# A change to a kernel

A Trainium2 kernel in raw Bass. Each change is traced through the code before it is run; then its result is given, and at the end why.

## The inputs

From the reference program:

~~~python
kernel_name = 'mk_adj_preln_d2_adj_r2_659172'
_drawn_inputs = setup_inputs
def setup_inputs(seed: int=0):
    np.random.seed(seed)
    _w = jnp.asarray
    def _rec_inputs():
        import jax
        import jax.numpy as jnp
        _gk = jax.random.key(seed)
        x = -0.0005207 + 1.001 * jax.random.normal(jax.random.fold_in(_gk, 1), (8192, 128), jnp.float32)
        _a = jax.random.bernoulli(jax.random.fold_in(_gk, 2), 0.00195312, (8192, 8192))
        _a = jnp.logical_or(_a, jnp.swapaxes(_a, -1, -2))
        _a = jnp.logical_or(_a, jnp.eye(8192, dtype=bool))
        _af = _a.astype(jnp.float32)
        adj = _af
        return (x, adj)
    x, adj = _rec_inputs()
    def _L0_gnn_setup():
        import jax, jax.numpy as jnp
        import numpy as np
        N = 4096
        D = 128
        ALPHA = 0.2
        NEG_INF = -9000000000000000.0
        key = jax.random.key(seed)
        k1, k2, k3, k4, k5, k6 = jax.random.split(key, 6)
        inputs = jax.random.normal(k1, (N, D), dtype=jnp.float32)
        adj = (jax.random.uniform(k2, (N, N)) < 32.0 / N).astype(jnp.float32)
        adj = jnp.maximum(adj, jnp.eye(N, dtype=jnp.float32))
        cmt_weight = jax.random.uniform(k3, (N, 1), dtype=jnp.float32)
        W = jax.random.normal(k4, (D, D), dtype=jnp.float32) * (1.0 / np.sqrt(D))
        a1 = jax.random.normal(k5, (D, 1), dtype=jnp.float32) * 0.1
        a2 = jax.random.normal(k6, (D, 1), dtype=jnp.float32) * 0.1
        return {'inputs': inputs, 'adj': adj, 'cmt_weight': cmt_weight, 'W': W, 'a1': a1, 'a2': a2}
    _L0_gnn_all = _L0_gnn_setup()
    _L0_gnn_in = {k: v for k, v in _L0_gnn_all.items() if k in ('cmt_weight', 'W', 'a1', 'a2')}
    del _L0_gnn_all
    def _L1_gnn_setup():
        import jax, jax.numpy as jnp
        import numpy as np
        N = 10000
        D = 128
        F = 128
        K = F // 8
        key = jax.random.key(seed)
        k1, k2, k3, k4, k5 = jax.random.split(key, 5)
        h = jax.random.normal(k1, (N, D), dtype=jnp.float32)
        adj = jax.random.uniform(k2, (N, N), dtype=jnp.float32)
        W1 = jax.random.normal(k3, (D, K), dtype=jnp.float32) * 0.05
        W2 = jax.random.normal(k4, (K, D, F), dtype=jnp.float32) * 0.05
        b = jax.random.normal(k5, (K, F), dtype=jnp.float32) * 0.05
        return {'h': h, 'adj': adj, 'W1': W1, 'W2': W2, 'b': b}
    _L1_gnn_all = _L1_gnn_setup()
    _L1_gnn_in = {k: v for k, v in _L1_gnn_all.items() if k in ('W1', 'W2', 'b')}
    del _L1_gnn_all
    return {'x': x, 'adj': adj, 'L0_gnn_cmt_weight': _L0_gnn_in['cmt_weight'], 'L0_gnn_W': _L0_gnn_in['W'], 'L0_gnn_a1': _L0_gnn_in['a1'], 'L0_gnn_a2': _L0_gnn_in['a2'], 'L1_gnn_W1': _L1_gnn_in['W1'], 'L1_gnn_W2': _L1_gnn_in['W2'], 'L1_gnn_b': _L1_gnn_in['b']}
def setup_inputs(seed=0):
    import zlib
    import numpy as np
    out = dict(_drawn_inputs(seed))
    spreads = {}
    factors = {'L0_gnn_a1': 6.427, 'L1_gnn_b': 6.357}
    for name, (base, spread) in spreads.items():
        noise = np.random.default_rng([zlib.crc32(name.encode()), seed]).standard_normal(out[name].shape)
        drawn = base * np.exp(spread * noise) if base else spread * noise
        out[name] = jnp.asarray(drawn.astype(out[name].dtype))
    for name, factor in factors.items():
        out[name] = (out[name] * factor).astype(out[name].dtype)
    return out
~~~

## The kernel

This version passes the check below. Parts that the changes do not touch are left out, as marked.

~~~python
from contextlib import ExitStack
import concourse.bass as bass
from concourse import mybir
FP32 = mybir.dt.float32
BF16 = mybir.dt.bfloat16
FP32R = mybir.dt.float32r
U8 = mybir.dt.uint8
U16 = mybir.dt.uint16
ALU = mybir.AluOpType
ACT = mybir.ActivationFunctionType
AX = mybir.AxisListType
EPS = 1e-5
SLOPE = 0.2
EDGE = 64.0
def build(nc, x, adj, W, a1, a2, W1, W2, b, out):
    N, D = x.shape
    K = W1.shape[1]
    P = 128
    T = 8
    BLK = P * T
    NB = N // BLK
    NT = NB * T
    C = T // 2
    HB = 512
    IT = NB // 2
    HT = T // 2
    assert NB == T and BLK == 2 * HB and D == P
    adj_v = adj.rearrange("(i p t) n -> i p t n", p=P, t=T)
    x_v = x.rearrange("(i p t) f -> i p t f", p=P, t=T)
    out_v = out.rearrange("(i p t) f -> i p t f", p=P, t=T)
    zrow_d = nc.dram_tensor("zrow_d", [NT, P], FP32).ap()
    maskT_d = nc.dram_tensor("maskT_d", [NB, NB, P, C * BLK], U16).ap()
    msg_d = nc.dram_tensor("msg_d", [P, NT, 2 * D], FP32R).ap()
    keep_d = nc.dram_tensor("keep_d", [P, NT, 2 * D], FP32).ap()
    credit_d = nc.dram_tensor("credit_d", [1, P], FP32).ap()
    ctx = ExitStack()
    with ctx:
        def sb(name, shape, dt=FP32):
            return ctx.enter_context(nc.sbuf_tensor(name, shape, dt))
        def bank(name):
            return ctx.enter_context(nc.psum_tensor(name, [P, HB], FP32))
        def sem(name):
            return ctx.enter_context(nc.semaphore(name))
        adj_sb = sb("adj_sb", [P, 4, HT * BLK])
        wh_mask = sb("wh_mask", [P, NT * (D + 2) + BLK * T // 2])
        mt = sb("mt", [P, 2, C, BLK], U16)
        msgs_at = nc.sbuf_base - 4 * (NT * (D + 2) + BLK * T // 2 + C * BLK)
        msgs = nc.alloc_sbuf_tensor_at("msgs", [P, NT, 2, D], FP32R, offset=msgs_at)
        mask32 = sb("mask32", [P, 2, 2, BLK], FP32R)
        p_sb = sb("p_sb", [P, 4, BLK])
        prod = sb("prod", [P, K, D])
        zb = sb("zb", [P, 2, BLK])
        ut = sb("ut", [P, T, D + 1])
        small = sb("small", [P, HB + D])
        wcat = sb("wcat", [P, K * D + K + D])
        wx_sb = sb("wx_sb", [P, D + 2])
        a12 = sb("a12", [P, 2])
        ident = sb("ident", [P, P])
        ident16 = sb("ident16", [P, P], BF16)
        zeros16 = sb("zeros16", [P, P], BF16)
        ones = sb("ones", [P, P])
        eps = sb("eps", [P, 1])
        xt = sb("xt", [P, T, D])
        keep = sb("keep", [P, 2, 2 * D])
        msg = sb("msg", [P, 2, 2 * D], FP32R)
        msg32 = sb("msg32", [P, D])
        xn = sb("xn", [P, D])
        hT = sb("hT", [P, D])
# ... lines 69 to 74 left out
        bcol = sb("bcol", [P, NT])
        qcol = sb("qcol", [P, NT])
        zcol = sb("zcol", [P, NT])
        ext = sb("ext", [P, 2])
# ... lines 79 to 86 left out
        empty = sb("empty", [P, T])
        rden = sb("rden", [P, T])
        whx = wh_mask[:, 0:NT * (D + 2)].rearrange("p (n f) -> p n f", f=D + 2)
        wh = whx[:, :, 0:D]
        fcol = whx[:, :, D:D + 2]
        w_sb = wx_sb[:, 0:D]
        wa = wx_sb[:, D:D + 2]
        m8 = wh_mask[:, NT * (D + 2):].bitcast(U8).rearrange("p (s t n) -> p s t n", s=2, t=T)
        mtb = mt[:, :, :, :].rearrange("p s c n -> p (s c n)").bitcast(U8)\
            .rearrange("p (s c n b) -> p s c n b", s=2, c=C, b=2)
        tr_sb = small[:, 0:D]
        hrep = small[:, D:2 * D]
        zT = small[0:NT, 2 * D:3 * D]
        b_sb = small[0:K, 3 * D:4 * D]
        w1T = small[0:K, HB:HB + D]
        xn8 = p_sb[:, 0:2, :].rearrange("p s (t f) -> p s t f", f=D)
        hT4 = zb[:, :, :].rearrange("p s (g n) -> p s g n", g=2)
        zdiag = prod[:, 0:T, :]
        stat8 = p_sb[:, 3, 0:NT * 6].rearrange("p (t s) -> p t s", s=6)
        mv8 = p_sb[:, 3, NT * 6:NT * 8].rearrange("p (t s) -> p t s", s=2)
        std8 = p_sb[:, 3, NT * 8:NT * 9]
        rstd8 = p_sb[:, 3, NT * 9:NT * 10]
        masks = adj_sb[:, :, :].rearrange("p s n -> p (s n)").bitcast(U8)\
            .rearrange("p (s i c n b) -> p s i c n b", s=4, i=2, c=C, b=2)
        masks_w = adj_sb[:, :, :].rearrange("p s n -> p (s n)").bitcast(U16)\
            .rearrange("p (s i w) -> p s i w", s=4, i=2)
        keeps = p_sb[:, :, :].rearrange("p s (n f) -> p (s n) f", f=2 * D)
        yT = prod[:, :, :].rearrange("p k f -> p (k f)")
        outs = zb[:, :, :].rearrange("p s (n f) -> p (s n) f", f=D)
        mt_ps = [bank("mt_ps0"), bank("mt_ps1")]
        ot_ps = [bank("ot_ps0"), bank("ot_ps1"), bank("ot_ps2")]
        hw_ps = [bank("hw_ps0"), bank("hw_ps1")]
        u_ps = ot_ps[2]
        h_ps = bank("h_ps")
        zbf = zb[:, :, :].rearrange("p s n -> p (s n)")
        acc_ps = [*mt_ps, *ot_ps[0:2]]
        y_ps = [*hw_ps, u_ps, h_ps]
        ROW = D + 1
        GROUPS = [(0, 3), (3, 6), (6, 8)]
        NODE = h_ps[:, D:D + K]
        BIAS = h_ps[:, D + K:D + K + D]
        par_in = sem("par_in")
        w2_in = sem("w2_in")
        x_in = [sem(f"x_in{i}") for i in range(NB)]
        consts = sem("consts")
        setup_pe = sem("setup_pe")
        setup_act = sem("setup_act")
# ... lines 134 to 149 left out
        adj_in = [sem(f"adj_in{q}") for q in range(4)]
        adj_cast = [sem(f"adj_cast{q}") for q in range(4)]
        turned = sem("turned")
        evicted = sem("evicted")
        mt_stored = [sem("mt_stored0"), sem("mt_stored1")]
        p_ready = sem("p_ready")
# ... lines 156 to 196 left out
        PERIOD = 7
        ORDER = (5, 0, 1, 2, 3, 4, 6, 7)
        def on_dve(first, t, ib):
            return ib == 0 or (first and t < T * PERIOD and t % PERIOD in (1, 4))
        def dve_count(first, t, ib):
            return sum(on_dve(first, v, h) for v in range(NT) for h in range(2) if (v, h) <= (t, ib))
        def act_count(first, t, ib):
            return sum(not on_dve(first, v, h) for v in range(NT) for h in range(2) if (v, h) <= (t, ib))
        first_dve = dve_count(True, NT, 0)
        first_act = act_count(True, NT, 0)
        def ends_block(jg):
            return isinstance(jg, int) and jg == IT - 1
        def attention_loop(eng, turn, start_block=None, end_block=None, alone=False):
            def one_block(ib, finish, last):
                if start_block:
                    start_block(ib, last)
                if alone or not finish:
                    turn(ib * IT, ib, 0, finish, False)
                with eng.Fori(1 if alone or not finish else 0, IT - 1) as jg:
                    turn(ib * IT + jg, ib, jg, finish, False)
                turn(ib * IT + IT - 1, ib, IT - 1, finish, last)
                if end_block:
                    end_block(ib)
# ... lines 220 to 224 left out
        def _(sp):
            def load_adj(ib, jg, p, h):
                q = 2 * p + h
                sp.dma_start(adj_sb[:, q, :].rearrange("p (t n) -> p t n", n=BLK),
                             adj_v[bass.ds(ib, 1), :, h * HT:(h + 1) * HT,
                                   bass.ds((2 * jg + p) * BLK, BLK)].rearrange("i p t n -> (i p) t n"))\
                  .then_inc(adj_in[q], 16)
# ... lines 232 to 237 left out
            def turn(i, ib, jg, finish, last):
                for p in range(2):
                    for h in range(2):
                        q = 2 * p + h
                        if not (isinstance(i, int) and i == 0 and p == 0):
                            sp.wait_ge(adj_cast[q], i)
                            load_adj(ib, jg, p, h)
            attention_loop(sp, turn)
            for q in range(4):
                sp.wait_ge(adj_cast[q], NB * IT)
            for p in range(2):
                sp.wait_ge(mt_stored[p], 16 * 2 * IT)
            def load_messages(s):
                o = ORDER[s]
                sp.dma_start(msgs[:, o * T:(o + 1) * T, :, :].rearrange("p n c f -> p (n c f)").bitcast(FP32),
                             msg_d[:, o * T:(o + 1) * T, :].rearrange("p n f -> p (n f)").bitcast(FP32))\
                  .then_inc(msgs_in[s], 16)
            def load_masks(ii, s):
# ... lines 256 to 265 left out
                sp.dma_start(masks_w[:, q, :, :],
                             maskT_d[ORDER[s], bass.ds(2 * ii, 2), :, :].rearrange("i p w -> p i w"))\
                  .then_inc(masks_in[q], 16)
            def load_kept(ii):
                sp.wait_ge(out_ready, ii * 4 + 4)
                sp.dma_start(keeps[:, :, :], keep_d[:, bass.ds(2 * T * ii, 2 * T), :]).then_inc(keeps_in, 16)
            for s in range(4):
                load_masks(0, s)
# ... lines 274 to 287 left out
                for s in range(NB):
                    load_masks(before + 1, s)
                sp.wait_ge(kept, NT + 2)
                load_kept(before + 1)
        @block.gpsimd
        def _(pool):
            pool.sem_inc(prod_read, 1)
            pool.sem_inc(kept, 1)
            pool.memset(ident[:, :], 0.0).then_inc(consts, 1)
            pool.memset(ident16[:, :], 0.0).then_inc(consts, 1)
            pool.wait_ge(consts, 2)
            for m in (ident, ident16):
                pool.affine_select(out=m[:, :], in_=m[:, :], compare_op=ALU.not_equal, fill=1.0, base=0,
                                   pattern=[[-1, P]], channel_multiplier=1).then_inc(consts, 1)
            pool.memset(zeros16[:, :], 0.0).then_inc(consts, 1)
            pool.memset(ones[:, :], 1.0).then_inc(consts, 1)
            pool.memset(eps[:, :], EPS).then_inc(consts, 1)
            pool.wait_ge(consts, 6)
            for stored in (msg_out[1], keep_out[1]):
                pool.dma_start(credit_d, ones[0:1, :]).then_inc(stored, 16)
                pool.wait_ge(stored, 16)
            def confirm(p, count):
                pool.wait_ge(msg_out[p], 16 * count)
                pool.wait_ge(keep_out[p], 16 * count)
                pool.sem_inc(kept, 1)
            def fold(m):
                for r, n in enumerate((8, 4, 2)):
                    if r:
                        pool.wait_ge(fold_step, 3 * m + r)
                    pool.tensor_tensor(prod[:, 0:n, :], prod[:, 0:n, :], prod[:, n:2 * n, :], ALU.add)\
                        .then_inc(fold_step, 1)
                pool.wait_ge(fold_step, 3 * m + 3)
                pool.tensor_tensor(msg32[:, :], prod[:, 0, :], prod[:, 1, :], ALU.add).then_inc(prod_read, 1)
            def finish_tile(p, u, m):
                confirm(1 - p, u + 1)
                for g in range(2):
                    pool.wait_ge(hw_scaled[g], 2 * m + 3)
                fold(m)
                high, low = msg[:, p, 0:D], msg[:, p, D:2 * D]
                pool.wait_ge(prod_read, m + 2)
                pool.sem_inc(past_pool, 1)
                pool.tensor_copy(high, msg32[:, :]).then_inc(cut_step, 1)
                pool.wait_ge(cut_step, 2 * m + 1)
                pool.tensor_tensor(low, msg32[:, :], high.bitcast(FP32), ALU.subtract).then_inc(cut_step, 1)
                pool.wait_ge(cut_step, 2 * m + 2)
                pool.sem_inc(past_pool, 1)
                pool.dma_start(msg_d[:, bass.ds(m, 1), :].bitcast(FP32), msg[:, p:p + 1, :].bitcast(FP32))\
                    .then_inc(msg_out[p], 16)
                pool.wait_ge(node_copied, 2 * m + 3)
                pool.wait_ge(xn_done, m + 1)
                pool.sem_inc(past_pool, 1)
                pool.dma_start(keep_d[:, bass.ds(m, 1), :], keep[:, p:p + 1, :]).then_inc(keep_out[p], 16)
            def load_z(ib):
                pool.dma_start(zbf[:, bass.ds((ib % 2) * BLK, BLK)],
                               zrow_d[bass.ds(ib * T, T), :].rearrange("t p -> (t p)").partition_broadcast(P))\
                    .then_inc(zb_in, 16)
            pool.wait_ge(z_stored, 16)
            def start_block(ib, last):
                if not last:
                    if not (isinstance(ib, int) and ib == 0):
                        pool.wait_ge(zb_in, 16 * ib)
                    pool.wait_ge(p_ready, T * NB * ib)
                    load_z(ib + 1)
            def finish_block(ib):
                with pool.Fori(0, IT) as jg:
                    for p in range(2):
                        u = ib * IT + jg
                        finish_tile(p, u, 2 * u + p)
# ... lines 356 to 386 left out
        def _(act):
            act.dma_start(w_sb[:, :], W).then_inc(par_in, 16)
            act.dma_start(a12[:, 0:1], a1).then_inc(par_in, 16)
            act.dma_start(a12[:, 1:2], a2).then_inc(par_in, 16)
            act.dma_start(b_sb[:, :], b).then_inc(par_in, 16)
            act.dma_start(wcat[:, K * D:K * D + K], W1).then_inc(par_in, 16)
            act.sem_inc(node_copied, 1)
            act.sem_inc(hw_scaled[0], 1)
            act.sem_inc(hw_scaled[1], 1)
            act.wait_ge(consts, 7)
            act.activation(std[:, :], eps[:, :], ACT.Sqrt)
            act.sem_inc(out_stored, 32)
            def deviation(i):
                act.wait_ge(mv8_done, i + 1)
                act.activation(std8[:, T * i:T * (i + 1)], mv8[:, T * i:T * (i + 1), 1], ACT.Sqrt, bias=eps[:, :])\
                   .then_inc(std8_done, 1)
            def relu_x(i):
                for g in range(2):
                    act.wait_ge(xnT_done, 2 * i + g + 1)
                    if i >= 2:
                        act.wait_ge(wh_done, 3 * (i - 2) + 2 + g)
                    act.activation(hT4[:, i % 2, g, :], mt_ps[g][:, :], ACT.Relu,
                                   accum_out=hsum[:, 2 * i + g:2 * i + g + 1]).then_inc(hT_done, 1)
            def take_wh(i):
                for g, (t0, t1) in enumerate(GROUPS):
                    act.wait_ge(wh_done, 3 * i + g + 1)
                    act.activation(whx[:, T * i + t0:T * i + t1, :].rearrange("p t f -> p (t f)"),
                                   ot_ps[g][:, 0:(t1 - t0) * (D + 2)], ACT.Copy).then_inc(wh_copied, 1)
            def cast(q, part, count, turned_before):
                act.wait_ge(adj_in[q], 16 * count)
                act.wait_ge(turned, turned_before)
                t = q % 2 * HT + part * (HT // 2)
                ins = act.activation(m8[:, q // 2, t:t + HT // 2, :].rearrange("p t n -> p (t n)"),
                                     adj_sb[:, q, part * (HT // 2) * BLK:(part + 1) * (HT // 2) * BLK], ACT.Copy,
                                     scale=EDGE)
                if part == 1:
                    ins.then_inc(adj_cast[q], 1)
            def evict(chunk, k, p, use):
                act.wait_ge(turned, chunk + 1)
                if k == 0 and not (isinstance(use, int) and use == 0):
                    act.wait_ge(p_ready, T * (2 * use + p - 1))
                    act.wait_ge(mt_stored[p], 16 * use)
                act.activation(mt[:, p, k, :], mt_ps[k % 2][:, :].bitcast(U16), ACT.Copy).then_inc(evicted, 1)
            deviation(0)
            act.wait_ge(setup_pe, 2)
            act.activation(tr_sb[:, :], u_ps[:, 0:D], ACT.Copy).then_inc(setup_act, 1)
            act.activation(w1T, u_ps[0:K, D:2 * D], ACT.Copy).then_inc(setup_act, 1)
            act.wait_ge(setup_pe, 4)
            act.activation(wa[:, :], h_ps[:, 0:2], ACT.Copy).then_inc(setup_act, 1)
            act.activation(wcat[:, K * D + K:], h_ps[:, D:2 * D], ACT.Copy).then_inc(setup_act, 1)
            deviation(1)
            relu_x(0)
# ... lines 439 to 444 left out
                if i < 5:
                    cast(i // 2, i % 2, 1, 0)
            act.activation(std[:, :], eps[:, :], ACT.Exp)
            evict(0, 0, 0, 0)
            act.wait_ge(setup_dve, 13)
            act.activation(zcol[:, :], zcol[:, :], ACT.Exp, scale=1.0 - SLOPE).then_inc(setup_act, 1)
            act.activation(qcol[:, :], fcol[:, :, 1], ACT.Exp, bias=shifts[:, 1:2], scale=SLOPE - 1.0)\
               .then_inc(setup_act, 1)
            act.activation(bcol[:, :], fcol[:, :, 1], ACT.Exp, bias=shifts[:, 0:1]).then_inc(setup_act, 1)
            for h in range(2):
                act.wait_ge(z0_done, h + 1)
                act.activation(zbf[:, h * HB:(h + 1) * HB], hw_ps[h][:, :], ACT.Copy).then_inc(z0_copied, 1)
            evict(1, 1, 0, 0)
            cast(2, 1, 1, 0)
            act.activation(std[:, :], eps[:, :], ACT.Sqrt)
            act.wait_ge(setup_pe, 8)
            act.activation(whsum[:, :], h_ps[:, 0:D], ACT.Copy).then_inc(setup_act, 1)
            act.activation(zT[:, :], h_ps[0:NT, D:D + P], ACT.Copy).then_inc(setup_act, 1)
            act.wait_ge(setup_act, 9)
            act.dma_start(zrow_d, zT[:, :]).then_inc(z_stored, 16)
            def relu_h(m):
                act.wait_ge(hps_done, m + 2)
                act.activation(hT[:, :], h_ps[:, 0:D], ACT.Relu).then_inc(h_done, 1)
            def finish_tile(k, p, u, m, t, pb, cast_ahead=None, relu_done=False):
                if k == 1:
                    act.wait_ge(mv_done, m + 2)
                    act.activation(std[:, :], mv[:, 1:2], ACT.Sqrt, bias=eps[:, :]).then_inc(std_done, 1)
                if k == 2:
                    if cast_ahead:
                        cast_ahead()
                if k == 2:
                    if not relu_done:
                        relu_h(m)
                    act.wait_ge(node_done, m + 1)
                    act.activation(node[:, :], NODE, ACT.Copy).then_inc(node_copied, 1)
                    act.wait_ge(kept, m + 1)
                    act.activation(keep[:, p, D:2 * D], BIAS, ACT.Copy).then_inc(node_copied, 1)
                    act.wait_ge(node_copied, 2 * m + 3)
                    act.wait_ge(prod_read, m + 1)
                if k >= 2:
                    for g in ((0, 1) if k == 2 else (2, 3)):
                        act.wait_ge(hw_done, 4 * m + g + 1)
                        for j in range(4):
                            head = 4 * g + j
                            ins = act.activation(prod[:, head, :], hw_ps[g % 2][:, j * D:(j + 1) * D], ACT.Copy,
                                                 scale=node[:, head:head + 1])
                        ins.then_inc(hw_scaled[g % 2], 1)
            def load_xt(pb):
                act.wait_ge(mv_done, T * pb + 1)
                act.dma_start(xt[:, :, :], x_v[bass.ds(pb, 1)].rearrange("i p t f -> (i p) t f")).then_inc(xt_in, 16)
            def copy_sums(ib):
                if not (isinstance(ib, int) and ib == 0):
                    act.wait_ge(u_read, T * ib)
                    act.wait_ge(den_read, ib)
                for h, (t0, t1) in enumerate(GROUPS):
                    if h < 2:
                        act.wait_ge(ot_done, 2 * ib + h + 1)
                    else:
                        act.wait_ge(p_used[3], 4 * IT * (ib + 1))
                    act.activation(ut[:, t0:t1, :].rearrange("p t f -> p (t f)"),
                                   ot_ps[h][:, 0:(t1 - t0) * ROW], ACT.Copy).then_inc(ot_copied, 1)
            def convert(ii, first, t):
                s, r = t // T, t % 2
                for ib in range(2):
                    if not on_dve(first, t, ib):
                        act.wait_ge(masks_in[s % 4], 16 * (ii * (NB // 4) + s // 4 + 1))
                        if not (first and t < 2):
                            act.wait_ge(conv_used[r][ib], ii * (NT // 2) + t // 2)
                        act.activation(mask32[:, r, ib, :], masks[:, s % 4, ib, t % T // 2, :, t % 2], ACT.Copy)\
                           .then_inc(conv_act, 1)
            def turn(i, ib, jg, finish, last):
                for p in range(2):
                    n = 2 * i + p
                    for k in range(C):
                        if k < 2:
                            evict(C * n + k + 2, k + 2, p, 0)
                        elif not (last and p == 1):
                            evict(C * n + k + 2, k - 2, 1 - p, i + p)
                        if k == 2:
                            act.wait_ge(evicted, C * n + C)
                            act.dma_start(maskT_d[bass.ds(2 * jg + p, 1), bass.ds(ib, 1), :, :]
                                          .rearrange("s i p w -> (s i p) w"),
                                          mt[:, p, :, :].rearrange("p c n -> p (c n)")).then_inc(mt_stored[p], 16)
                        if ends_block(jg) and p == 1 and k == 2:
                            load_xt(ib)
                        if ends_block(jg) and p == 1 and k == 3:
                            if last:
                                convert(0, True, 0)
                            copy_sums(ib)
                        ahead = None if last else lambda: cast(2 * p, 1, i + 2, C * n + C)
                        if finish:
                            u = i - IT
                            finish_tile(k, p, u, 2 * u + p, 2 * jg + p, ib - 1, ahead)
                        elif k == 2 and ahead:
                            ahead()
                        if isinstance(i, int) and i == 0 and p == 0 and k == 0:
                            for part in range(2):
                                cast(3, part, 1, 0)
                        elif k == 0:
                            if not (last and p == 1):
                                cast(3 if p == 0 else 1, 1, i + 1 + p, C * n)
                        if k == 1 and not last:
                            cast(2 * p, 0, i + 2, C * n + C)
                        if k == 2 and not last:
                            cast(2 * p + 1, 0, i + 2, C * n + C)
            attention_loop(act, turn)
            def take_bank(ii, ib):
                act.wait_ge(conv_used[1][ib], (ii + 1) * (NT // 2))
                act.wait_ge(y_turned, 4 * ii + 4)
                act.activation(yT[:, 2 * ib * HB:(2 * ib + 1) * HB], acc_ps[2 * ib][:, :], ACT.Copy, scale=1.0 / EDGE)\
                   .then_inc(y_act, 1)
            def store_out(ii, h):
                act.wait_ge(out_ready, 4 * ii + 2 * h + 6)
                act.dma_start(out_v[bass.ds(2 * ii + h, 1)].rearrange("i p t f -> (i p) t f"),
                              outs[:, h * T:(h + 1) * T, :]).then_inc(out_stored, 16)
            convert(0, True, 1)
# ... lines 561 to 588 left out
            act.wait_ge(out_stored, 16 * NB + 32)
        @block.tensor
        def _(pe):
            pe.sem_inc(hps_done, 1)
            pe.sem_inc(y_turned, 4)
            def idle_run(count):
                for _ in range(count):
                    pe.matmul(hw_ps[0][:, :], zeros16[:, :], zeros16[:, :].unsqueeze(1).to_broadcast([P, 4, P]),
                              start=True, stop=True)
            pe.wait_ge(consts, 7)
            idle_run(24)
            pe.wait_ge(par_in, 80)
            pe.transpose(u_ps[:, 0:D], w_sb[:, :], ident[:, :]).then_inc(setup_pe, 1)
            pe.transpose(u_ps[0:K, D:2 * D], wcat[:, K * D:K * D + K], ident[:, :]).then_inc(setup_pe, 1)
            pe.wait_ge(setup_act, 2)
            pe.matmul(h_ps[:, 0:2], tr_sb[:, :], a12[:, :], start=True, stop=True).then_inc(setup_pe, 1)
            pe.matmul(h_ps[:, D:2 * D], w1T, b_sb[:, :], start=True, stop=True).then_inc(setup_pe, 1)
            pe.wait_ge(setup_act, 4)
            def turn_x(i, g):
                pe.wait_ge(xn8_done, i + 1)
                if i:
                    pe.wait_ge(hT_done, 2 * (i - 1) + g + 1)
                for j in range(4):
                    ins = pe.transpose(mt_ps[g][:, j * D:(j + 1) * D], xn8[:, i % 2, 4 * g + j, :], ident[:, :])
                ins.then_inc(xnT_done, 1)
            def project(i):
                for g, (t0, t1) in enumerate(GROUPS):
                    if i:
                        pe.wait_ge(wh_copied, 3 * (i - 1) + g + 1)
                    for t in range(t0, t1):
                        pe.wait_ge(hT_done, 2 * i + t // 4 + 1)
                        ins = pe.matmul(ot_ps[g][:, (t - t0) * (D + 2):(t - t0 + 1) * (D + 2)],
                                        hT4[:, i % 2, t // 4, t % 4 * P:(t % 4 + 1) * P], wx_sb[:, :], start=True, stop=True)
                        if t == t1 - 1:
                            ins.then_inc(wh_done, 1)
# ... lines 624 to 626 left out
            idle_run(4)
            for i in range(NB):
                if i + 1 < NB:
                    for g in range(2):
                        turn_x(i + 1, g)
                project(i)
                if i < NB - 1:
                    idle_run(4)
            def turn_mask(chunk, k, p, casts):
                if k == 0:
                    for h in range(2):
                        pe.wait_ge(adj_cast[2 * p + h], casts)
                if not (isinstance(chunk, int) and chunk < 2):
                    pe.wait_ge(evicted, chunk - 1)
                words = mt_ps[k % 2][:, :].bitcast(BF16)
                for t in range(T):
                    ins = pe.transpose(words[:, t * P:(t + 1) * P],
                                       m8[:, p, t, :].bitcast(BF16)[:, k:BLK // 2:C], ident16[:, :])
                ins.then_inc(turned, 1)
            pe.wait_ge(hT_done, 2 * NB)
            turn_mask(0, 0, 0, 1)
            turn_mask(1, 1, 0, 1)
            pe.wait_ge(setup_dve, 4)
            pe.transpose(h_ps[0:2, 0:P], ext[:, :], ident[:, :]).then_inc(setup_pe, 1)
            pe.wait_ge(setup_dve, 6)
            pe.matmul(h_ps[:, HB // 2:HB // 2 + 2], ones[0:2, :], extd[:, :], start=True, stop=True)\
              .then_inc(setup_pe, 1)
            idle_run(4)
            for h in range(2):
                pe.wait_ge(diag_done, h + 1)
                pe.matmul(hw_ps[h][:, :], ones[:, :], zdiag[:, 4 * h:4 * h + 4, :].rearrange("p t f -> p (t f)"),
                          start=True, stop=True).then_inc(z0_done, 1)
            pe.wait_ge(setup_dve, 13)
            pe.matmul(h_ps[:, 0:D], hrep[:, :], w_sb[:, :], start=True, stop=True).then_inc(setup_pe, 1)
            pe.transpose(h_ps[0:NT, D:D + P], zcol[:, :], ident[:, :]).then_inc(setup_pe, 1)
            def finish_tile(k, m, pb):
                if k == 2:
                    pe.wait_ge(h_done, m + 1)
                    pe.matmul(h_ps[:, D:D + K + D], hT[:, :], wcat[:, K * D:], start=True, stop=True)\
                      .then_inc(node_done, 1)
                if k >= 2:
                    for g in ((0, 1) if k == 2 else (2, 3)):
                        pe.wait_ge(hw_scaled[g % 2], 2 * m + g // 2 + 1)
                        pe.matmul(hw_ps[g % 2][:, :], hT[:, :], wcat[:, g * HB:(g + 1) * HB], start=True, stop=True)\
                          .then_inc(hw_done, 1)
            def finish_turn_h(m):
                pe.wait_ge(xn_done, m + 1)
                pe.wait_ge(node_copied, 2 * m + 1)
                pe.transpose(h_ps[:, 0:D], xn[:, :], ident[:, :]).then_inc(hps_done, 1)
            pe.wait_ge(w2_in, 16)
            def half_turn(ib, jg, p, finish, last):
                i = ib * IT + jg
                n = 2 * i + p
                m = 2 * (i - IT) + p
                if not finish:
                    pe.wait_ge(wh_scaled, n + 2)
                    pe.sem_inc(past_pe, 1)
                for k in range(C):
                    if k < 2:
                        turn_mask(C * n + k + 2, k + 2, p, 0)
                    elif not (last and p == 1):
                        turn_mask(C * n + k + 2, k - 2, 1 - p, i + 1 + p)
                    for b_ in range(2):
                        r = 2 * (k % 2) + b_
                        pe.wait_ge(p_ready, 2 * (C * n + k) + b_ + 1)
                        begin = isinstance(jg, int) and jg == 0 and p == 0 and k == 0 and b_ == 0
                        end = ends_block(jg) and p == 1 and k == C - 1 and b_ == 1
                        rows = whx[:, bass.ds((2 * jg + p) * T + 2 * k + b_, 1), 0:ROW].rearrange("p t f -> p (t f)")
                        for h, (t0, t1) in enumerate(GROUPS):
                            if begin and finish:
                                pe.sem_inc(past_pe, 1)
# ... lines 698 to 704 left out
                        ins.then_inc(p_used[r], 1)
                        if finish and k == 2 and b_ == 0:
                            finish_turn_h(m)
                    if finish:
                        finish_tile(k, m, ib - 1)
            def blocks(ib, finish, last):
                half_turn(ib, 0, 0, finish, False)
                with pe.Fori(0, IT - 1) as jg:
                    half_turn(ib, jg, 1, finish, False)
                    half_turn(ib, jg + 1, 0, finish, False)
                half_turn(ib, IT - 1, 1, finish, last)
# ... lines 716 to 719 left out
            def turn_result(ii):
                pe.wait_ge(y_act, 2 * ii + 2)
                pe.wait_ge(y_dve, 2 * ii + 2)
                pe.wait_ge(out_ready, 4 * ii + 4)
                for g in range(4):
                    for j in range(4):
                        ins = pe.transpose(y_ps[g][:, j * P:(j + 1) * P],
                                           yT[:, (4 * g + j) * P:(4 * g + j + 1) * P], ident[:, :])
                    ins.then_inc(y_turned, 1)
            def gather(ii, first):
                for t in range(NT):
# ... lines 731 to 735 left out
                    for ib in range(2):
# ... lines 737 to 750 left out
                        for c in range(2):
                            for h in range(2):
                                ins = pe.matmul(acc_ps[2 * ib + h][:, :], msgs[:, ORDER[s] * T + t % T, c, :],
                                                mask32[:, r, ib, h * HB:(h + 1) * HB],
                                                start=t == 0 and c == 0, stop=t == NT - 1 and c == 1)
                        ins.then_inc(conv_used[r][ib], 1)
# ... lines 757 to 765 left out
                    if t == 1 and not first:
                        turn_result(ii - 1)
            pe.wait_ge(evicted, C * NB * NB)
            gather(0, True)
            with pe.Fori(1, NB // 2) as ii:
# ... lines 771 to 773 left out
        def _(dve):
            dve.sem_inc(mv_done, 1)
            dve.sem_inc(out_ready, 4)
            def statistics(i):
                dve.wait_ge(x_in[i], 16)
                for n in range(T * i, T * (i + 1)):
                    ins = dve.bn_stats(stat8[:, n, :], wh[:, n, :])
                ins.then_inc(stats8, 1)
                dve.wait_ge(stats8, i + 1)
                for n in range(T * i, T * (i + 1)):
                    ins = dve.bn_aggr(mv8[:, n, :], stat8[:, n, :])
                ins.then_inc(mv8_done, 1)
            def norm(i):
                dve.wait_ge(std8_done, i + 1)
                dve.reciprocal(rstd8[:, T * i:T * (i + 1)], std8[:, T * i:T * (i + 1)]).then_inc(rstd8_done, 1)
                dve.wait_ge(rstd8_done, i + 1)
                if i >= 2:
                    dve.wait_ge(xnT_done, 2 * (i - 1))
                for t in range(T):
                    n = T * i + t
                    ins = dve.tensor_scalar(xn8[:, i % 2, t, :], wh[:, n, :], mv8[:, n, 0:1], rstd8[:, n:n + 1],
                                            ALU.subtract, ALU.mult)
                ins.then_inc(xn8_done, 1)
# ... lines 797 to 809 left out
            dve.wait_ge(setup_dve, 5)
            dve.tensor_scalar(extd[:, :], ident[0:2, 0:2], ext2[:, 0:1], None, ALU.mult).then_inc(setup_dve, 1)
            dve.wait_ge(setup_pe, 6)
            dve.tensor_copy(gmm[:, :], h_ps[:, HB // 2:HB // 2 + 2]).then_inc(setup_dve, 1)
# ... lines 814 to 823 left out
            for h in range(2):
                dve.tensor_tensor(zdiag[:, 4 * h:4 * h + 4, :], ident[:, :].unsqueeze(1).to_broadcast([P, 4, P]),
                                  zcol[:, 4 * h:4 * h + 4].unsqueeze(2).to_broadcast([P, 4, P]), ALU.mult)\
                   .then_inc(diag_done, 1)
            def scale_rows(n):
                rows = wh[:, bass.ds(n * T, T), :]
                dve.tensor_tensor(rows, rows, bcol[:, bass.ds(n * T, T)].unsqueeze(2).to_broadcast([P, T, D]),
                                  ALU.mult).then_inc(wh_scaled, 1)
            dve.wait_ge(setup_act, 7)
            dve.tensor_copy(whx[:, :, D], bcol[:, :]).then_inc(wh_scaled, 1)
            scale_rows(0)
            def finish_tile(k, p, u, m, t, pb):
                x1 = keep[:, p, 0:D]
                if k == 0:
                    dve.wait_ge(den_read, pb + 1)
                    dve.scalar_tensor_tensor(att[:, :], whsum[:, :], empty[:, bass.ds(t, 1)],
                                             ut[:, bass.ds(t, 1), 0:D].rearrange("p t f -> p (t f)"),
                                             ALU.mult, ALU.add).then_inc(u_read, 1)
                elif k == 1:
                    dve.wait_ge(u_read, m + 1)
                    dve.tensor_scalar(att[:, :], att[:, :], rden[:, bass.ds(t, 1)], 0.0, ALU.mult, ALU.max)\
                       .then_inc(x1_step, 1)
                    dve.wait_ge(x1_step, 3 * m + 1)
                    dve.wait_ge(xt_in, 16 * (pb + 1))
                    dve.wait_ge(kept, m + 1)
                    dve.tensor_tensor(x1, att[:, :], xt[:, bass.ds(t, 1), :].rearrange("p t f -> p (t f)"), ALU.add)\
                       .then_inc(x1_step, 1)
                    dve.wait_ge(x1_step, 3 * m + 2)
                    dve.bn_stats(stat[:, :], x1).then_inc(x1_step, 1)
                    dve.wait_ge(x1_step, 3 * m + 3)
                    dve.sem_inc(past_dve, 1)
                    dve.bn_aggr(mv[:, :], stat[:, :]).then_inc(mv_done, 1)
                elif k == 2:
                    dve.wait_ge(std_done, m + 1)
                    dve.reciprocal(rstd[:, :], std[:, :]).then_inc(rstd_done, 1)
                    dve.wait_ge(rstd_done, m + 1)
                    dve.wait_ge(hps_done, m + 1)
                    dve.tensor_scalar(xn[:, :], x1, mv[:, 0:1], rstd[:, :], ALU.subtract, ALU.mult)\
                       .then_inc(xn_done, 1)
            def weigh(n, i, ib, p, k, b_, tile):
                r = 2 * (k % 2) + b_
                dve.wait_ge(p_used[r], 4 * i + 2 * p + k // 2)
                dve.scalar_tensor_tensor(p_sb[:, r, :], zbf[:, bass.ds((ib % 2) * BLK, BLK)],
                                         qcol[:, bass.ds(tile + b_, 1)], mtb[:, p, k, :, b_],
                                         ALU.max, ALU.mult).then_inc(p_ready, 1)
            def turn(i, ib, jg, finish, last):
                for p in range(2):
                    n = 2 * i + p
                    u = i - IT
                    for k in range(C):
                        c = C * n + k
                        tile = (2 * jg + p) * T + 2 * k
                        dve.wait_ge(evicted, c + 1)
                        weighed = p == 0 and k == 0 and isinstance(jg, int) and jg == 0
                        if not weighed:
                            weigh(n, i, ib, p, k, 0, tile)
                        if finish and k < 3:
                            finish_tile(k, p, u, 2 * u + p, 2 * jg + p, ib - 1)
                        if not weighed:
                            weigh(n, i, ib, p, k, 1, tile)
                        if not finish and k == 1 and not (ends_block(jg) and p == 1):
                            scale_rows(n + 1)
            def start_weights(ib):
                if isinstance(ib, int) and ib == 0:
                    dve.wait_ge(z0_copied, 2)
                else:
                    dve.wait_ge(zb_in, 16 * ib)
                dve.wait_ge(evicted, C * NB * ib + 1)
                for b_ in range(2):
                    weigh(NB * ib, IT * ib, ib, 0, 0, b_, 0)
            def convert(ii, first, t):
                s, r = t // T, t % 2
                for ib in range(2):
                    if on_dve(first, t, ib):
                        dve.wait_ge(masks_in[s % 4], 16 * (ii * (NB // 4) + s // 4 + 1))
                        if not (first and t < 2):
                            dve.wait_ge(conv_used[r][ib], ii * (NT // 2) + t // 2)
                        dve.tensor_copy(mask32[:, r, ib, :], masks[:, s % 4, ib, t % T // 2, :, t % 2])\
                           .then_inc(conv_dve, 1)
            def end_block(ib):
                if not (isinstance(ib, int) and ib == NB - 1):
                    start_weights(ib + 1)
                else:
                    for t in range(2):
                        convert(0, True, t)
                dve.wait_ge(ot_copied, 3 * ib + 3)
                dve.tensor_scalar(empty[:, :], ut[:, :, D], 0.0, None, ALU.is_equal).then_inc(den_step, 1)
                dve.wait_ge(den_step, 2 * ib + 1)
                dve.scalar_tensor_tensor(den[:, :], empty[:, :], float(N), ut[:, :, D], ALU.mult, ALU.add)\
                   .then_inc(den_step, 1)
                dve.wait_ge(den_step, 2 * ib + 2)
                dve.reciprocal(rden[:, :], den[:, :]).then_inc(den_read, 1)
            start_weights(0)
            attention_loop(dve, turn, None, end_block, alone=True)
            def take_bank(ii, ib):
                h = 2 * ib + 1
                dve.wait_ge(conv_used[1][ib], (ii + 1) * (NT // 2))
                dve.wait_ge(y_turned, 4 * ii + 4)
                dve.tensor_scalar(yT[:, h * HB:(h + 1) * HB], acc_ps[h][:, :], 1.0 / EDGE, None, ALU.mult)\
                   .then_inc(y_dve, 1)
# ... lines 924 to 934 left out
            def finish_last(mi, steps):
                for k in steps:
                    finish_tile(k, mi % 2, (NB - 1) * IT + mi // 2, (NB - 1) * T + mi, mi, NB - 1)
# ... lines 938 to 961 left out
_INS = ["x", "adj", "L0_gnn_W", "L0_gnn_a1", "L0_gnn_a2", "L1_gnn_W1", "L1_gnn_W2", "L1_gnn_b"]
def kernel(**inputs):
# ... lines 964 to 968 left out
    for name in _INS:
        a = _np.ascontiguousarray(inputs[name])
        arrays[f"in_{name}_dram"] = a
        args.append(nc.dram_tensor(f"in_{name}_dram", a.shape, mybir.dt.from_np(a.dtype), kind="ExternalInput").ap())
    shape = inputs["x"].shape
    args.append(nc.dram_tensor("out_0_dram", shape, FP32, kind="ExternalOutput").ap())
# ... lines 975 to 978 left out
~~~

## The check

Each version is built for the chip and then run in the instruction-level simulator with its race detector on. The run must end, and the outputs must be finite and agree with the reference within bounds. A version can fail by a data race, a semaphore race, a deadlock, NaN or inf, wrong values, a read of memory that it has not written, or a refusal by the build. The simulator fills memory that was never written with NaN and refuses most reads of bytes that still belong to an earlier tile.

## Change 1, to the kernel above

~~~diff
--- before.py
+++ after.py
@@ -45,6 +45,8 @@
         wh_mask = sb("wh_mask", [P, NT * (D + 2) + BLK * T // 2])
         mt = sb("mt", [P, 2, C, BLK], U16)
         msgs_at = nc.sbuf_base - 4 * (NT * (D + 2) + BLK * T // 2 + C * BLK)
+        m8_at = nc.sbuf_base - 4 * (BLK * T // 2 + C * BLK)
+        m8_words = nc.alloc_sbuf_tensor_at("m8_words", [P, 2, T, BLK // 4], FP32, offset=m8_at)
         msgs = nc.alloc_sbuf_tensor_at("msgs", [P, NT, 2, D], FP32R, offset=msgs_at)
         mask32 = sb("mask32", [P, 2, 2, BLK], FP32R)
         p_sb = sb("p_sb", [P, 4, BLK])
@@ -56,7 +58,6 @@
         wx_sb = sb("wx_sb", [P, D + 2])
         a12 = sb("a12", [P, 2])
         ident = sb("ident", [P, P])
-        ident16 = sb("ident16", [P, P], BF16)
         zeros16 = sb("zeros16", [P, P], BF16)
         ones = sb("ones", [P, P])
         eps = sb("eps", [P, 1])
@@ -93,7 +94,7 @@
         wa = wx_sb[:, D:D + 2]
         m8 = wh_mask[:, NT * (D + 2):].bitcast(U8).rearrange("p (s t n) -> p s t n", s=2, t=T)
         mtb = mt[:, :, :, :].rearrange("p s c n -> p (s c n)").bitcast(U8)\
-            .rearrange("p (s c n b) -> p s c n b", s=2, c=C, b=2)
+            .rearrange("p (s c n b) -> p s c n b", s=2, c=2, b=4)
         tr_sb = small[:, 0:D]
         hrep = small[:, D:2 * D]
         zT = small[0:NT, 2 * D:3 * D]
@@ -107,7 +108,7 @@
         std8 = p_sb[:, 3, NT * 8:NT * 9]
         rstd8 = p_sb[:, 3, NT * 9:NT * 10]
         masks = adj_sb[:, :, :].rearrange("p s n -> p (s n)").bitcast(U8)\
-            .rearrange("p (s i c n b) -> p s i c n b", s=4, i=2, c=C, b=2)
+            .rearrange("p (s i c n b) -> p s i c n b", s=4, i=2, c=2, b=4)
         masks_w = adj_sb[:, :, :].rearrange("p s n -> p (s n)").bitcast(U16)\
             .rearrange("p (s i w) -> p s i w", s=4, i=2)
         keeps = p_sb[:, :, :].rearrange("p s (n f) -> p (s n) f", f=2 * D)
@@ -294,15 +295,13 @@
             pool.sem_inc(prod_read, 1)
             pool.sem_inc(kept, 1)
             pool.memset(ident[:, :], 0.0).then_inc(consts, 1)
-            pool.memset(ident16[:, :], 0.0).then_inc(consts, 1)
-            pool.wait_ge(consts, 2)
-            for m in (ident, ident16):
-                pool.affine_select(out=m[:, :], in_=m[:, :], compare_op=ALU.not_equal, fill=1.0, base=0,
-                                   pattern=[[-1, P]], channel_multiplier=1).then_inc(consts, 1)
+            pool.wait_ge(consts, 1)
+            pool.affine_select(out=ident[:, :], in_=ident[:, :], compare_op=ALU.not_equal, fill=1.0, base=0,
+                               pattern=[[-1, P]], channel_multiplier=1).then_inc(consts, 1)
             pool.memset(zeros16[:, :], 0.0).then_inc(consts, 1)
             pool.memset(ones[:, :], 1.0).then_inc(consts, 1)
             pool.memset(eps[:, :], EPS).then_inc(consts, 1)
-            pool.wait_ge(consts, 6)
+            pool.wait_ge(consts, 4)
             for stored in (msg_out[1], keep_out[1]):
                 pool.dma_start(credit_d, ones[0:1, :]).then_inc(stored, 16)
                 pool.wait_ge(stored, 16)
@@ -393,7 +392,7 @@
             act.sem_inc(node_copied, 1)
             act.sem_inc(hw_scaled[0], 1)
             act.sem_inc(hw_scaled[1], 1)
-            act.wait_ge(consts, 7)
+            act.wait_ge(consts, 5)
             act.activation(std[:, :], eps[:, :], ACT.Sqrt)
             act.sem_inc(out_stored, 32)
             def deviation(i):
@@ -451,10 +450,10 @@
             act.activation(qcol[:, :], fcol[:, :, 1], ACT.Exp, bias=shifts[:, 1:2], scale=SLOPE - 1.0)\
                .then_inc(setup_act, 1)
             act.activation(bcol[:, :], fcol[:, :, 1], ACT.Exp, bias=shifts[:, 0:1]).then_inc(setup_act, 1)
+            evict(1, 1, 0, 0)
             for h in range(2):
                 act.wait_ge(z0_done, h + 1)
                 act.activation(zbf[:, h * HB:(h + 1) * HB], hw_ps[h][:, :], ACT.Copy).then_inc(z0_copied, 1)
-            evict(1, 1, 0, 0)
             cast(2, 1, 1, 0)
             act.activation(std[:, :], eps[:, :], ACT.Sqrt)
             act.wait_ge(setup_pe, 8)
@@ -462,6 +461,7 @@
             act.activation(zT[:, :], h_ps[0:NT, D:D + P], ACT.Copy).then_inc(setup_act, 1)
             act.wait_ge(setup_act, 9)
             act.dma_start(zrow_d, zT[:, :]).then_inc(z_stored, 16)
+            evict(2, 2, 0, 0)
             def relu_h(m):
                 act.wait_ge(hps_done, m + 2)
                 act.activation(hT[:, :], h_ps[:, 0:D], ACT.Relu).then_inc(h_done, 1)
@@ -510,16 +510,16 @@
                         act.wait_ge(masks_in[s % 4], 16 * (ii * (NB // 4) + s // 4 + 1))
                         if not (first and t < 2):
                             act.wait_ge(conv_used[r][ib], ii * (NT // 2) + t // 2)
-                        act.activation(mask32[:, r, ib, :], masks[:, s % 4, ib, t % T // 2, :, t % 2], ACT.Copy)\
+                        act.activation(mask32[:, r, ib, :], masks[:, s % 4, ib, t % T // 4, :, t % 4], ACT.Copy)\
                            .then_inc(conv_act, 1)
             def turn(i, ib, jg, finish, last):
                 for p in range(2):
                     n = 2 * i + p
                     for k in range(C):
-                        if k < 2:
-                            evict(C * n + k + 2, k + 2, p, 0)
+                        if k == 0:
+                            evict(C * n + 3, 3, p, 0)
                         elif not (last and p == 1):
-                            evict(C * n + k + 2, k - 2, 1 - p, i + p)
+                            evict(C * n + k + 3, k - 1, 1 - p, i + p)
                         if k == 2:
                             act.wait_ge(evicted, C * n + C)
                             act.dma_start(maskT_d[bass.ds(2 * jg + p, 1), bass.ds(ib, 1), :, :]
@@ -595,7 +595,7 @@
                 for _ in range(count):
                     pe.matmul(hw_ps[0][:, :], zeros16[:, :], zeros16[:, :].unsqueeze(1).to_broadcast([P, 4, P]),
                               start=True, stop=True)
-            pe.wait_ge(consts, 7)
+            pe.wait_ge(consts, 5)
             idle_run(24)
             pe.wait_ge(par_in, 80)
             pe.transpose(u_ps[:, 0:D], w_sb[:, :], ident[:, :]).then_inc(setup_pe, 1)
@@ -633,15 +633,14 @@
                 if i < NB - 1:
                     idle_run(4)
             def turn_mask(chunk, k, p, casts):
-                if k == 0:
-                    for h in range(2):
-                        pe.wait_ge(adj_cast[2 * p + h], casts)
+                if k < 2:
+                    pe.wait_ge(adj_cast[2 * p + k], casts)
                 if not (isinstance(chunk, int) and chunk < 2):
                     pe.wait_ge(evicted, chunk - 1)
-                words = mt_ps[k % 2][:, :].bitcast(BF16)
-                for t in range(T):
+                words = mt_ps[k % 2][:, :]
+                for t in range(HT):
                     ins = pe.transpose(words[:, t * P:(t + 1) * P],
-                                       m8[:, p, t, :].bitcast(BF16)[:, k:BLK // 2:C], ident16[:, :])
+                                       m8_words[:, p, k % 2 * HT + t, k // 2:BLK // 4:2], ident[:, :])
                 ins.then_inc(turned, 1)
             pe.wait_ge(hT_done, 2 * NB)
             turn_mask(0, 0, 0, 1)
@@ -659,6 +658,7 @@
             pe.wait_ge(setup_dve, 13)
             pe.matmul(h_ps[:, 0:D], hrep[:, :], w_sb[:, :], start=True, stop=True).then_inc(setup_pe, 1)
             pe.transpose(h_ps[0:NT, D:D + P], zcol[:, :], ident[:, :]).then_inc(setup_pe, 1)
+            turn_mask(2, 2, 0, 1)
             def finish_tile(k, m, pb):
                 if k == 2:
                     pe.wait_ge(h_done, m + 1)
@@ -682,10 +682,10 @@
                     pe.wait_ge(wh_scaled, n + 2)
                     pe.sem_inc(past_pe, 1)
                 for k in range(C):
-                    if k < 2:
-                        turn_mask(C * n + k + 2, k + 2, p, 0)
+                    if k == 0:
+                        turn_mask(C * n + 3, 3, p, 0)
                     elif not (last and p == 1):
-                        turn_mask(C * n + k + 2, k - 2, 1 - p, i + 1 + p)
+                        turn_mask(C * n + k + 3, k - 1, 1 - p, i + 1 + p)
                     for b_ in range(2):
                         r = 2 * (k % 2) + b_
                         pe.wait_ge(p_ready, 2 * (C * n + k) + b_ + 1)
@@ -864,16 +864,15 @@
                 r = 2 * (k % 2) + b_
                 dve.wait_ge(p_used[r], 4 * i + 2 * p + k // 2)
                 dve.scalar_tensor_tensor(p_sb[:, r, :], zbf[:, bass.ds((ib % 2) * BLK, BLK)],
-                                         qcol[:, bass.ds(tile + b_, 1)], mtb[:, p, k, :, b_],
+                                         qcol[:, bass.ds(tile + b_, 1)], mtb[:, p, k // 2, :, 2 * (k % 2) + b_],
                                          ALU.max, ALU.mult).then_inc(p_ready, 1)
             def turn(i, ib, jg, finish, last):
                 for p in range(2):
                     n = 2 * i + p
                     u = i - IT
                     for k in range(C):
-                        c = C * n + k
                         tile = (2 * jg + p) * T + 2 * k
-                        dve.wait_ge(evicted, c + 1)
+                        dve.wait_ge(evicted, C * n + 2 * (k // 2) + 2)
                         weighed = p == 0 and k == 0 and isinstance(jg, int) and jg == 0
                         if not weighed:
                             weigh(n, i, ib, p, k, 0, tile)
@@ -888,7 +887,7 @@
                     dve.wait_ge(z0_copied, 2)
                 else:
                     dve.wait_ge(zb_in, 16 * ib)
-                dve.wait_ge(evicted, C * NB * ib + 1)
+                dve.wait_ge(evicted, C * NB * ib + 2)
                 for b_ in range(2):
                     weigh(NB * ib, IT * ib, ib, 0, 0, b_, 0)
             def convert(ii, first, t):
@@ -898,7 +897,7 @@
                         dve.wait_ge(masks_in[s % 4], 16 * (ii * (NB // 4) + s // 4 + 1))
                         if not (first and t < 2):
                             dve.wait_ge(conv_used[r][ib], ii * (NT // 2) + t // 2)
-                        dve.tensor_copy(mask32[:, r, ib, :], masks[:, s % 4, ib, t % T // 2, :, t % 2])\
+                        dve.tensor_copy(mask32[:, r, ib, :], masks[:, s % 4, ib, t % T // 4, :, t % 4])\
                            .then_inc(conv_dve, 1)
             def end_block(ib):
                 if not (isinstance(ib, int) and ib == NB - 1):
~~~

### Trace

1. The diff, hunk by hunk.
 - `m8_at`, `m8_words`: an FP32 alias [P,2,8,256] over part of `wh_mask`.
 - `ident16` is removed.
 - `mtb` and `masks` are regrouped from c=4, b=2 to c=2, b=4.
 - Pool constants: `consts` ends at 5 instead of 7, and its waits become 1, 4 and 5.
 - ACT setup: `evict(1,...)` moves ahead of the z0 copies, and `evict(2,2,0,0)` is added.
 - Both `convert` bodies index `t % T // 4`, `t % 4`.
 - ACT `turn`: step k evicts chunk 4n+k+3.
 - PE `turn_mask`: four FP32 transposes per chunk, with one cast wait for each of k=0 and k=1. Chunk 2 is turned in setup, and step k turns 4n+k+3.
 - DVE: `weigh` has a new byte index, and the `evicted` waits become 4n+2(k//2)+2 and 32ib+2.

2. Does the alias fall on the mask bytes? `wh_mask` has 64*130*4 = 33280 bytes, then 16384 for m8. `mt` has 2*4*1024*2 = 16384 = 4*C*BLK. `m8_at` is base - 32768, which is `wh_mask` start + 33280, where `m8` starts. The alias size is 2*8*256*4 = 16384, equal to m8. The base is read before either fixed-offset allocation. The writer of those bytes is `cast`, through `m8`. `msgs` already aliases `wh_mask` and `mt` by the same base arithmetic, so sizes and offsets agree.

3. What lands in `mt`? For chunk k, tile row t' and column c, the transpose input is word k//2+2c of mask row tile (k%2)*4+t'. The output is 4*128 FP32 = 2048 bytes, exactly one bank. `evict` copies 1024 U16, also 2048 bytes. U16 values pass through FP32 exactly. Even k holds tiles 0..3 and odd k holds 4..7, so chunks 2q and 2q+1 join into 1024 words of four bytes. Byte b of word n is adjacency column 4(q+2c)+b = 8c+4q+b. `weigh` at step k takes q=k//2, b=2(k%2)+b_, giving 8c+2k+b_, which is the column of tile 2k+b_. For k=3, b_=1 that is 8c+7. `convert` at t%8=6 takes q=1, b=2, giving 8c+6. DRAM rows are still 8192 bytes, and 2*1024*4 = 8192.

4. Can FP32 spoil the bit patterns? Bytes are 0 or 0x40, since EDGE is 64. 0x40404040 is finite, and no pattern has an all-ones exponent, so neither NaN nor infinity arises. Some words are subnormal, such as 0x00000040. The Trainium skill's PSUM page says transposes write the input dtype uncast. The former BF16 words contained 0x0040, a subnormal of the same exponent class widened to FP32, and the version with them gives right masks. Even computed as a product with the identity, each sum has one nonzero term. A little doubt remains over FP32 subnormals specifically, but no printed fact makes them fail. Operand, output and identity are all FP32, so dtypes match.

5. Constants. Pool increments: ident memset 1, select 2, zeros16 3, ones 4, eps 5. The select waits for 1. The DMA from `ones` waits for 4, which includes `ones`. ACT and PE wait for 5, which includes eps. No printed wait still asks for 6 or 7. Lines 797-809 and others are left out and cannot be judged.

6. Setup order. PE turns chunk 0 after `adj_cast[0]` >= 1 and chunk 1 after `adj_cast[1]` >= 1. The setup casts of q=0 and q=1 both precede ACT's `evict(0,...)`. ACT's moved `evict(1,...)` waits turned >= 2, and PE issues that turn before its z0 matmuls, so no cycle forms. PE chunk 2 waits evicted >= 1, freeing `mt_ps[0]`. ACT `evict(2,...)` waits turned >= 3, and PE turns it after `setup_pe` 8, which ACT has already waited for. Both `mt_ps` banks were earlier read by `relu_x`; `pe.wait_ge(hT_done, 2 * NB)` covers them.

7. Steady loop, PE against ACT. At n=0: PE steps 0..3 turn chunks 3,4,5,6, waiting evicted >= 2,3,4,5. Setup evictions give 3. ACT step 0 gives 4 and step 1 gives 5, so each PE step k needs ACT step k-2, and ACT step k needs PE step k. At n=1 the chunks are 7..10 with indices 3,0,1,2, contiguous. For the last half n=63 only chunk 255 is turned and evicted, totalling 256 = C*NB*NB, the value PE awaits before `gather`.

8. Are the cast waits sufficient when chunk index 0 moves to step 1? Index 0 reads only tiles 0..3, cast by q=2(1-p). At n=0 that is `adj_cast[2]` >= 1, given by the setup `cast(2, 1, 1, 0)`. Index 1 at step 2 reads tiles 4..7 and needs `adj_cast[3]` >= 1, given by ACT step 0. At n=5 (i=2, p=1): index 0 needs `adj_cast[0]` >= 4, cast at n=4 step 2 with count i+2 = 4. Index 1 needs `adj_cast[1]` >= 4, cast at n=5 step 0 with count i+1+p = 4. Indices 2 and 3 follow on PE after those waits. The moved need is met.

9. Overwriting m8. The casts at steps 1 and 2 wait turned >= 4n+4, which covers all four chunks of slot p. The step 0 cast waits turned >= 4n, covering the other slot's last chunk, 4n-1. Both remain enough with the half-wise reads.

10. Overwriting `mt`. Index 0 is now evicted at ACT step 1 of half n into slot 1-p. It waits `p_ready` >= T*(2*use+p-1). For n=5: slot 0, use=3, giving 8*5 = 40, all weights of halves 0..4. `mt_stored[0]` >= 48 covers three stores, from halves 0, 2 and 4, the latest issued at n=4 step 2. Could the earlier `p_ready` wait close a cycle? DVE in half n-1 needs evicted at most 4n, already met, and finishing work from ACT half n-1, already issued. The store at step 2 waits evicted >= 4n+4, while evictions at steps 1 and 2 touch the other slot. No read and write overlap there.

11. DVE. k=0,1 need chunks 4n and 4n+1, hence 4n+2. k=2,3 need chunk 4n+3, hence 4n+4. The latter comes from ACT step 0 of the same half, which waits on PE step 0, itself turning before its `p_ready` wait. `start_weights(1)` waits 34: chunk 33 is evicted at ACT step 2 of n=7, after PE steps 0 and 1, whose weights DVE produced in that turn. It does not depend on `end_block`.

12. The end. `msgs` overwrites m8 and `mt`. SP first waits all `adj_cast` and both `mt_stored` at 128. The final stores imply 256 evictions, which imply every transpose through `m8_words` has finished. DVE's later `mt` reads are guarded, if at all, in left-out lines, which the diff does not touch; their `p_ready` meaning is unchanged.

13. Weighing. Layout, casts, banks and counts all agree. The riskiest new access is the step 1 transpose of index 0 through `m8_words`, closed by `pe.wait_ge(adj_cast[2 * p + k], casts)` with the half-wise tile choice. The remaining risk is FP32 subnormal treatment and unprinted waits on `consts`. The forecast is that the check passes.

Verdict before the run: it passes the check (chance of passing: 85 in 100).

### Result

The version passed the check. It also gave the right result on a Trainium2 chip.

## Why change 1 passed

A near version deadlocked:

~~~text
DeadlockException: Deadlock detected!
simulate(): machine quiescent with 53 timeline(s) still parked — deadlock:
  core 0 I-2681: parked on SemWait { wait: SyncWait { sync_type: semaphore, id: 110, ant_name: Some("consts"), wait_mode: sem_ge_imm, wait_value: Some(7), wait_reg: None }, receive_overhead_ns: 29 }
  core 0 I-2698: parked on DeviceAcq
~~~

From that version to this one:

~~~diff
--- before.py
+++ after.py
@@ -302,5 +302,5 @@
             pool.memset(ones[:, :], 1.0).then_inc(consts, 1)
             pool.memset(eps[:, :], EPS).then_inc(consts, 1)
-            pool.wait_ge(consts, 5)
+            pool.wait_ge(consts, 4)
             for stored in (msg_out[1], keep_out[1]):
                 pool.dma_start(credit_d, ones[0:1, :]).then_inc(stored, 16)
@@ -393,5 +393,5 @@
             act.sem_inc(hw_scaled[0], 1)
             act.sem_inc(hw_scaled[1], 1)
-            act.wait_ge(consts, 7)
+            act.wait_ge(consts, 5)
             act.activation(std[:, :], eps[:, :], ACT.Sqrt)
             act.sem_inc(out_stored, 32)
@@ -596,5 +596,5 @@
                     pe.matmul(hw_ps[0][:, :], zeros16[:, :], zeros16[:, :].unsqueeze(1).to_broadcast([P, 4, P]),
                               start=True, stop=True)
-            pe.wait_ge(consts, 7)
+            pe.wait_ge(consts, 5)
             idle_run(24)
             pe.wait_ge(par_in, 80)
~~~

The easiest break is the startup count of `consts`. With `ident16` gone, Pool increments it five times: memset and `affine_select` of `ident`, then `zeros16`, `ones` and `eps`. The printed ACT and PE waits are both `wait_ge(consts, 5)`, so they can be met. That rule is in the code: a wait above the total of all increments never ends.

The near version kept `act.wait_ge(consts, 7)` and `pe.wait_ge(consts, 7)`. Its message shows I-2681 parked on `consts` with `wait_value: Some(7)`. It names no engine, so ACT or PE is likely. What holds I-2698 on `DeviceAcq` is not said. In the kernel before the change there were seven increments, and those two met the 7.

The other risk is that a chunk now takes only four row tiles, and index 0 is turned a step earlier in numbering. `pe.wait_ge(adj_cast[2 * p + k], casts)` orders each half read through `m8_words` behind the cast that wrote it. Index 0 reads tiles 0 to 3 and index 1 reads tiles 4 to 7. The layouts agree as well: step k reads column 8c+2k+b_, the column of tile 2k+b_. The simulator and the chip runs both gave right values.

The trace in hindsight. The forecast was right. Step 5 decided it by counting `consts` to 5 against waits of 4 and 5; steps 3, 7, 8 and 11 hold on recount. Step 12 is false: after "both `mt_stored` at 128" it says "The final stores imply 256 evictions". 128 is `16 * 2 * IT` with IT = 4, the eighth store of each slot out of 32. Those are halves 14 and 15, which imply at least 64 evictions. The printed waits therefore do not show the last `m8_words` transposes finished before `msgs` is loaded over them; any further wait is in left-out lines. The passing run met no race there. The doubt of step 4 over FP32 subnormals and the doubt over unprinted `consts` waits are settled, the first on the chip too.

To carry over. When a change removes instructions that increment a shared startup semaphore, recount the total and compare every engine's wait on it. When a wait is taken to mean the last of a series, divide its value by the increment first.
